# A change to a kernel

A Trainium2 kernel in Tile for eight cores. Each change is traced through the code before it is run; then its result is given, and at the end why.

## The inputs

From the reference program:

~~~python
kernel_name = 'mk_adj_resnorm_d4_adj_r2_f6f165'
~~~

The reference program's inputs, by name, type and shape, before any split over the cores:

~~~text
x: bfloat16 [4096, 128]
adj: bfloat16 [4096, 4096]
L0_gnn_W1: bfloat16 [128, 128]
L0_gnn_f1: bfloat16 [4096]
L0_gnn_W2: bfloat16 [128, 128]
L0_gnn_f2: bfloat16 [4096]
L1_gnn_beta: bfloat16 [1]
L2_gnn_W_msg: bfloat16 [128, 128]
L2_gnn_b_msg: bfloat16 [128]
L2_gnn_W_ih: bfloat16 [384, 128]
L2_gnn_W_hh: bfloat16 [384, 128]
L2_gnn_b_ih: bfloat16 [384]
L2_gnn_b_hh: bfloat16 [384]
L3_gnn_W_self: bfloat16 [128, 128]
L3_gnn_W_neigh: bfloat16 [128, 128]
~~~

## The kernel

This version passes the check below. Parts that the changes do not touch are left out, as marked.

~~~python
import concourse.bass as bass
from concourse import mybir
from concourse.replica_groups import CoreAddress, get_dma_mask_from_physical, logical_to_physical_core_id
F32 = mybir.dt.float32
BF16 = mybir.dt.bfloat16
ALU = mybir.AluOpType
ACT = mybir.ActivationFunctionType
ENG = mybir.EngineType
ROWS = ("core_a", "core_b", "hbm")
GROUP = [list(range(8))]
EPS = 1e-5
EPS_N = 1e-7 * EPS / (128.0 + 1e-7)
CHUNKS = ((0, 1), (1, 1), (2, 2))
OUTS = ((0, 2), (2, 1), (3, 1))
def input_shard_spec():
    return {
        "adj": (ROWS, None),
        "L0_gnn_f1": (ROWS,),
        "L0_gnn_f2": (ROWS,),
    }
def kernel(tc, ins, outs):
    nc = tc.nc
    x, adj, out = ins["x"], ins["adj"], outs[0]
    V, S, T, G = nc.vector, nc.scalar, nc.tensor, nc.gpsimd
# ... lines 25 to 28 left out
    ):
        ones = const.tile([128, 128], BF16, name="ones")
        V.memset(ones[:], 1.0)
        ident = const.tile([128, 128], BF16, name="ident")
        G.affine_select(out=ident[:], in_=ones[:], compare_op=ALU.is_equal, fill=0.0, base=0,
                        pattern=[[-1, 128]], channel_multiplier=1)
        epsc = const.tile([128, 1], F32, name="epsc")
        V.memset(epsc[:], EPS)
        mhalf = const.tile([128, 4], F32, name="mhalf")
        V.memset(mhalf[:], -0.5)
        adjn = const.tile([128, 8, 4, 512], BF16, name="adjn")
        xall = const.tile([128, 8, 4, 128], BF16, name="xall")
# ... lines 41 to 43 left out
        def load_w(eng, *ks):
            for k in ks:
                w[k] = const.tile([128, 128], BF16, name=k)
                eng.dma_start(out=w[k][:], in_=ins[k][:, :])
        f1 = const.tile([128, 4], BF16, name="f1")
        def load_adj(r, a=0, b=4):
            nc.sync.dma_start(out=adjn[:, r, a:b, :], in_=adjv[:, r, a:b, :])
        def load_x(r):
            nc.sync.dma_start(out=xall[:, r, :, :], in_=xv[:, r, :, :])
# ... lines 53 to 63 left out
        f2 = const.tile([128, 4], BF16, name="f2")
        nc.sync.dma_start(out=f2[:], in_=ins["L0_gnn_f2"][:].rearrange("(p t) -> p t", t=4))
        beta = const.tile([128, 1], BF16, name="beta")
        nc.sync.dma_start(out=beta[:], in_=ins["L1_gnn_beta"][:].unsqueeze(0).to_broadcast([128, 1]))
        for k in ("L2_gnn_W_ih", "L2_gnn_W_hh"):
            w[k] = const.tile([128, 3, 128], BF16, name=k)
# ... lines 70 to 72 left out
        xloc = const.tile([128, 4, 128], BF16, name="xloc")
        nc.sync.dma_start(out=xloc[:], in_=x[bass.ds(pid * 512, 512), :].rearrange("(p t) d -> p t d", t=4))
        bmsg = const.tile([128, 1], BF16, name="bmsg")
        nc.sync.dma_start(out=bmsg[:], in_=ins["L2_gnn_b_msg"][:].rearrange("(p o) -> p o", o=1))
        bih = const.tile([128, 3], BF16, name="bih")
        nc.sync.dma_start(out=bih[:], in_=ins["L2_gnn_b_ih"][:].rearrange("(g p) -> p g", p=128))
        bhh = const.tile([128, 3], BF16, name="bhh")
        nc.sync.dma_start(out=bhh[:], in_=ins["L2_gnn_b_hh"][:].rearrange("(g p) -> p g", p=128))
        brow = const.tile([128, 384], BF16, name="brow")
# ... lines 82 to 84 left out
        AT = const.tile([128, 8, 4, 512], BF16, name="AT")
        ET = const.tile([128, 8, 4, 512], BF16, name="ET")
        sets = []
        for k in range(3):
            sets.append([const.tile([128, 8, n * 130], BF16, name="g%d_%d" % (k, c)) for c, (_, n) in enumerate(CHUNKS)])
        names = {"s1": 0, "xw2": 1, "s2": 0, "xn": 1, "x1": 2, "x2": 0, "x3": 1, "fin": 2}
        wid = {n: (130 if n in ("x1", "xw2") else 128) for n in names}
        chs = {n: (OUTS if n == "fin" else CHUNKS) for n in names}
        gfull = {n: [sets[s][c] for c in range(3)] for n, s in names.items()}
        gat = {n: [gfull[n][c][:, :, 0:chs[n][c][1] * wid[n]] for c in range(3)] for n in names if n != "fin"}
        mine = {n: [const.tile([128, chs[n][c][1], wid[n]], BF16, name="m_%s%d" % (n, c)) for c in range(3)] for n in names}
        for n in ("s2", "x2", "x3"):
            mine[n] = [mine[n][c][:] for c in range(2)] + [mine[n][2][:, k:k + 1, :] for k in range(2)]
            gat[n] = gat[n][:2] + [gfull[n][2][:, :, k * 128:(k + 1) * 128] for k in range(2)]
        gfull["fin"] = [sets[2][2], sets[0][2], sets[0][2]]
        gat["fin"] = [sets[2][2][:, :, 0:256], sets[0][2][:, :, 0:128], sets[0][2][:, :, 128:256]]
        fin_sems = [4 * list(names).index("fin") + c for c in range(3)]
        for c in range(3):
            V.memset(mine["x1"][c][:, :, 128:130], 1.0)
            V.memset(mine["xw2"][c][:, :, 128:130], 1.0)
        cc_cm = tc.collective(replica_groups=GROUP, shared_outs=[g[:] for s in sets for g in s], sems=4 * len(names))
        cc = cc_cm.__enter__()
        order = list(names)
        def gather(n, c):
            sem = cc.sems[order.index(n) * 4 + c]
            inc = cc.remote_dma_broadcast_einops(gat[n][c], mine[n][c][:, :, :].rearrange("p t d -> p (t d)"),
                                                 remote_sem=sem, repeat="R p f -> S p R f")
            cc.wait_inc(sem, inc, acquire=[gat[n][c]])
        def xj(n, c, r, tt):
            wd = wid[n]
            return gfull[n][c][:, r, tt * wd:(tt + 1) * wd]
        plan = []
        def at(t, fn, *a):
            plan.append((t, len(plan), fn, a))
        def chain(t, steps):
            for d, fn in steps:
                at(t, fn)
                t += d + 0.2
            return t
        def put(t, steps):
            for o, fn in steps:
                at(t + o, fn)
        def run():
            for t, _, fn, a in sorted(plan, key=lambda e: e[:2]):
                fn(*a)
        def greedy(ops):
            end, free, left = {}, {}, dict(ops)
            while left:
                cand = []
                for n, (prio, eng, dur, deps, fn) in left.items():
                    if all(d in end for d in deps if isinstance(d, tuple)):
                        s = free.get(eng, 0.0)
                        for d in deps:
                            if not isinstance(d, tuple):
                                s = max(s, d)
                            elif ops[d][1] != eng:
                                s = max(s, end[d] + 0.2)
                            elif eng != "PE":
                                s = max(s, end[d] + 0.13)
                        cand.append((round(s, 3), prio, len(cand), n))
                assert cand, [(n, [d for d in e[3] if isinstance(d, tuple) and d not in end]) for n, e in list(left.items())[:4]]
                s, _, _, n = min(cand)
                _, eng, dur, _, fn = left.pop(n)
                if fn:
                    at(s, fn)
                end[n] = s + dur
                if eng:
                    free[eng] = s + dur
            return end
        pools = {}
        def open_pool(key, **kw):
            cm = tc.psum_pool(name=key, **kw)
            pools[key] = (cm, cm.__enter__())
        def close_pool(key):
            pools.pop(key)[0].__exit__(None, None, None)
        def bank(shape, dt, name):
            return pools["pp"][1].tile(shape, dt, name=name, tag="pp")
        ms = tc.manual_schedule(engines={ENG.PE, ENG.DVE, ENG.Activation, ENG.Pool})
        ms.__enter__()
        open_pool("pp", bufs=4)
        wtmp = const.tile([128, 4], BF16, name="wtmp")
        S.activation(wtmp[:], ones[:, 0:4], ACT.Exp)
        pwarm = bank([128, 512], F32, "pwarm")
        for k in range(23):
            T.matmul(pwarm[:, 0:128], ones[:], ones[:], start=True, stop=True)
        acc1 = [accp.tile([128, n * 128], F32, name="a%d" % c, tag="a%d" % c) for c, (_, n) in enumerate(CHUNKS)]
        amx = const.tile([128, 4, 512], BF16, name="amx")
        def load_tr(r, h):
            pt = bank([128, 4, 256], BF16, "pt")
            for t in range(2):
                for q in range(4):
                    T.transpose(pt[:, q, t * 128:(t + 1) * 128], adjn[:, r, 2 * h + t, q:512:4], ident[:])
            o = AT[:, r, :, h * 256:(h + 1) * 256]
            if h == 0:
                V.tensor_copy(o, pt[:])
            else:
                S.copy(o, pt[:])
        tr7 = {}
        def tr7_t(h, g):
            tr7[h, g] = pt = bank([128, 2, 256], BF16, "pt")
            for t in range(2):
                for q in range(2):
                    T.transpose(pt[:, q, t * 128:(t + 1) * 128], adjn[:, 7, 2 * h + t, 2 * g + q:512:4], ident[:])
        def tr7_c(h, g):
            (V.tensor_copy if g else S.copy)(AT[:, 7, 2 * g:2 * g + 2, h * 256:(h + 1) * 256], tr7[h, g][:])
        def max7(h):
            V.tensor_tensor(amx[:, 2 * h:2 * h + 2, :], amx[:, 2 * h:2 * h + 2, :], adjn[:, 7, 2 * h:2 * h + 2, :], ALU.max)
        def load_max(r):
            if r == 1:
                V.tensor_tensor(amx[:], adjn[:, 0, :, :], adjn[:, 1, :, :], ALU.max)
            elif r > 1:
                V.tensor_tensor(amx[:], amx[:], adjn[:, r, :, :], ALU.max)
        def load_mm(r, gs):
            for g in gs:
                t0, nt = CHUNKS[g]
                for t in range(4):
                    T.matmul(acc1[g][:], xall[:, r, t, :], AT[:, r, t, t0 * 128:(t0 + nt) * 128],
                             start=(r == 0 and t == 0), stop=(r == 7 and t == 3))
# ... lines 203 to 210 left out
        MM = 0.066
        def proj_chain(n, wt, c, accs, relu, scale):
            t0, nt = CHUNKS[c]
            h = {}
            def a():
                h["y"] = work.tile([128, nt * 128], BF16, name="yT%d" % c)
                if relu:
                    V.tensor_scalar(h["y"][:], accs[c][:], 0.0, None, ALU.max)
                elif c < 2:
                    S.copy(h["y"][:], accs[c][:])
                else:
                    V.tensor_copy(h["y"][:], accs[c][:])
            def b():
                h["p"] = bank([128, nt, 128], F32, "ps")
                for k in range(nt):
                    T.matmul(h["p"][:, k, :], h["y"][:, k * 128:(k + 1) * 128], wt[:], start=True, stop=True)
            def d():
                if scale is None:
                    V.tensor_copy(mine[n][c][:, :, 0:128], h["p"][:])
                else:
                    V.tensor_tensor(mine[n][c][:, :, 0:128], h["p"][:],
                                    scale[:, t0:t0 + nt].unsqueeze(2).to_broadcast([128, nt, 128]), ALU.mult)
                gather(n, c)
# ... lines 234 to 252 left out
        for t, (_, fn) in zip((2.55, 3.0, 3.35), pc):
            at(T1 + t, fn)
        def stage(n, natural, T0, posts, width=128, seeded=None, gaps=(0, 0), planned=False):
            accs = {}
            gs = [(t * 128, 128) for t in range(4)] if natural else [(t0 * 128, k * 128) for t0, k in CHUNKS]
            def mm(g, c, r, tt, st, sp):
                if g not in accs:
                    accs[g] = accp.tile([128, width if natural else gs[g][1]], F32, name="a%d" % g, tag="a%d" % g)
                if seeded and st:
                    seeded(g, accs)
                a = AT[:, r, CHUNKS[c][0] + tt, gs[g][0]:gs[g][0] + gs[g][1]]
                st = st and not seeded
                if natural:
                    T.matmul(accs[g][:], a, gfull[n][c][:, r, tt * wid[n]:tt * wid[n] + width], start=st, stop=sp)
                else:
                    T.matmul(accs[g][:], xj(n, c, r, tt), a, start=st, stop=sp)
# ... lines 269 to 283 left out
        def warm(t0, t1, every, pool, tag):
            h = {}
            def go():
                if not h:
                    h["t"] = pool().tile([128, 128], F32, name="wm", tag=tag)
                T.matmul(h["t"][:], ones[:], ones[:], start=True, stop=True)
            t = t0
            while t < t1:
                at(t, go)
                t += every
        am = const.tile([128, 4], BF16, name="am")
        amrow = const.tile([128, 512], BF16, name="amrow")
        bwrow = const.tile([128, 512], BF16, name="bwrow")
        bw = const.tile([128, 4], BF16, name="bw")
        hold = {}
        def spread(key, src, dst):
            def a():
                d = work.tile([128, 4, 128], BF16, name="dg")
                V.tensor_tensor(d[:], ident[:].unsqueeze(1).to_broadcast([128, 4, 128]),
                                src[:].unsqueeze(2).to_broadcast([128, 4, 128]), ALU.mult)
                hold[key] = d
            def b():
                hold[key, 1] = bank([128, 512], F32, "pr")
                T.matmul(hold[key, 1][:], ones[:], hold[key][:].rearrange("p t d -> p (t d)"), start=True, stop=True)
            def c():
                V.tensor_copy(dst[:], hold[key, 1][:])
            return [(0.4, a), (0.5, b), (0.4, c)]
        def rm1():
            V.tensor_tensor(amx[:, :, 0:256], amx[:, :, 0:256], amx[:, :, 256:512], ALU.max)
            V.tensor_tensor(amx[:, :, 0:128], amx[:, :, 0:128], amx[:, :, 128:256], ALU.max)
            V.tensor_reduce(am[:], amx[:, :, 0:128], mybir.AxisListType.X, ALU.max)
        f2f = const.tile([128, 4], F32, name="f2f")
        def bw1():
            V.tensor_copy(f2f[:], f2[:])
            c2 = work.tile([128, 4], F32, name="c2")
            V.tensor_scalar(c2[:], am[:], 1.0, 1e9, ALU.subtract, ALU.mult)
            V.tensor_tensor(c2[:], c2[:], c2[:], ALU.mult)
            b2 = work.tile([128, 3], F32, name="b2")
            V.tensor_copy(b2[:, 0:1], beta[:])
            V.tensor_scalar(b2[:, 1:2], beta[:], b2[:, 0:1], float(2.0 ** 50), ALU.mult, ALU.mult)
            V.tensor_scalar(b2[:, 2:3], beta[:], 1.0 / (128.0 + 1e-7), None, ALU.mult)
            V.tensor_scalar(b2[0:1, 0:1], beta[0:1, :], b2[0:1, 0:1], None, ALU.mult)
            V.tensor_scalar(big[:], b2[0:1, 0:1], 2500.0, None, ALU.is_gt)
            V.tensor_scalar(bw[:], c2[:], b2[:, 1:2], b2[:, 2:3], ALU.is_lt, ALU.mult)
        big = const.tile([1, 1], mybir.dt.int32, name="big")
        def load_big():
            hold["big"] = nc.values_load(big[0:1, 0:1], engines={ENG.PE, ENG.DVE, ENG.Activation, ENG.Pool, ENG.SP}, min_val=0, max_val=1)
        difs = {}
        def f_dif(r, h, eng):
            d = work.tile([128, 2, 512], BF16, name="dif", bufs=4)
            eng.tensor_tensor(d[:], AT[:, r, 2 * h:2 * h + 2, :], amrow[:].unsqueeze(1).to_broadcast([128, 2, 512]), ALU.subtract)
            difs[r, h] = d
        def f_exp(r, h):
            S.activation(ET[:, r, 2 * h:2 * h + 2, :], difs[r, h][:], ACT.Exp, scale=1e9)
        todo = [(r, h) for h in range(2) for r in range(8)]
        def exps(t, k, eng=V):
            for q in range(k):
                if todo:
                    rh = todo.pop(0)
                    at(t, f_dif, *rh, eng)
                    t += 0.65 if eng is V else 1.9
                    at(t + 0.15, f_exp, *rh)
        wT = const.tile([128, 7, 128], BF16, name="wT")
        bmsgf = const.tile([128, 1], F32, name="bmsgf")
        bin_ = const.tile([128, 1], F32, name="bin_")
        bhn = const.tile([128, 1], F32, name="bhn")
        cen = const.tile([128, 128], BF16, name="cen")
        wsi = const.tile([128, 2, 128], BF16, name="wsi")
        wq = const.tile([128, 2, 128], BF16, name="wq")
        w3h = const.tile([128, 384], BF16, name="w3h")
        w15 = const.tile([128, 384], BF16, name="w15")
        cw = const.tile([128, 128], BF16, name="cw")
        def gc1():
            pw = bank([128, 8, 128], BF16, "pw")
            T.transpose(pw[:, 0, :], w["L2_gnn_W_msg"][:], ident[:])
            for g in range(3):
                T.transpose(pw[:, 1 + g, :], w["L2_gnn_W_ih"][:, g, :], ident[:])
                T.transpose(pw[:, 4 + g, :], w["L2_gnn_W_hh"][:, g, :], ident[:])
            hold["pw"] = pw
        def gc1v():
            V.tensor_copy(wT[:], hold["pw"][:, 0:7, :])
            V.tensor_scalar(cen[:], ident[:], 1.0 / 128.0, None, ALU.subtract)
            V.tensor_copy(wsi[:, 0, :], w["L3_gnn_W_neigh"][:])
            V.tensor_tensor(wsi[:, 1, :], w["L3_gnn_W_self"][:], ident[:], ALU.add)
        def gc2a():
            hold["pq"] = bank([128, 2, 128], F32, "pq")
            for k in range(2):
                T.matmul(hold["pq"][:, k, :], wsi[:, k, :], cen[:], start=True, stop=True)
        def gc2b():
            V.tensor_copy(wq[:], hold["pq"][:])
        def gc2():
            hold["pc"] = pc = accp.tile([128, 4, 128], F32, name="pc", tag="a2")
            T.matmul(pc[:, 0, :], cen[:], ident[:], start=True, stop=True)
            for k in range(2):
                T.matmul(pc[:, 1 + k, :], wq[:, k, :], cen[:], start=True, stop=True)
            T.matmul(pc[:, 3, :], cen[:], wT[:, 0, :], start=True, stop=True)
        def gc3(k):
            pc = hold["pc"]
            if k < 2:
                V.tensor_scalar((w3h, w15)[k][:], pc[:, 0:3, :].rearrange("p a b -> p (a b)"), (0.5, 1.5)[k], None, ALU.mult)
            else:
                V.tensor_copy(cw[:], pc[:, 3, :])
        def gc4():
            V.tensor_copy(bmsgf[:], bmsg[:])
            V.tensor_copy(bin_[:], bih[:, 2:3])
            V.tensor_scalar(bhn[:], bhh[:, 2:3], 0.5, None, ALU.mult)
        rdeg = const.tile([128, 4], F32, name="rdeg")
        T2 = T1 + 2.65
# ... lines 392 to 394 left out
        exps(T2 + 4.1, 2)
        T3 = stage("s1", False, T2, lambda c, accs: proj_chain("xw2", w["L0_gnn_W2"], c, accs, True, None))
        def post3(t, accs):
            def a():
                V.tensor_scalar(mine["s2"][t][:, 0, :], accs[t][:, 0:128], f2f[:, t:t + 1], None, ALU.mult)
                gather("s2", t)
            def b():
                V.tensor_scalar(rdeg[:, t:t + 1], accs[t][:, 128:129], 1.0, None, ALU.max)
            return [(0.3, a), (0.1, b)]
        exps(T3 + 0.5, 2, G)
# ... lines 405 to 411 left out
        at(T3 + 7.6, gc4)
        T4 = stage("xw2", True, T3, post3, width=129)
        sp_bw = [fn for _, fn in spread("bw", bw, bwrow)]
        at(T4 - 1.6, sp_bw[0])
        at(T4 + 1.0, lambda: V.reciprocal(rdeg[:], rdeg[:]))
        qT = const.tile([128, 512], BF16, name="qT")
        def bn(z, key):
            hold[key, "st"] = work.tile([128, 6], F32, name="st", bufs=6)
            V.bn_stats(hold[key, "st"][:], z)
        def aggr(key):
            hold[key] = work.tile([128, 2], F32, name="mv", bufs=8)
            V.bn_aggr(hold[key][:], hold[key, "st"][:])
        def add_eps(o, key, eps):
            V.tensor_scalar(o, hold[key][:, 1:2], float(eps), None, ALU.add)
        def pow_(key, k):
            hold[key, "rs"] = work.tile([128, k], F32, name="rs%d" % k, bufs=6)
            G.tensor_tensor(hold[key, "rs"][:], hold[key, "ve"][:], mhalf[:, 0:k], ALU.pow)
        def ve(key, k):
            hold[key, "ve"] = work.tile([128, k], F32, name="ve%d" % k, bufs=6)
        def norm(o, z, key, r):
            V.tensor_scalar(o, z, hold[key][:, 0:1], r, ALU.subtract, ALU.mult)
        ops = {}
        TAG = (1, 0, 2, 3)
        def add(t, new):
            for n, (prio, eng, d, deps, fn) in new.items():
                ops[n, t] = (prio, eng, d, [(k, t) if isinstance(k, str) else k for k in deps], fn)
        acc4 = {}
        def mm4(g, c, r):
            if g not in acc4:
                acc4[g] = accp.tile([128, 128], F32, name="s4_%d" % g, tag="a%d" % g)
                T.matmul(acc4[g][:], ident[:], xloc[:, g, :], start=True, stop=False)
            T.matmul(acc4[g][:], AT[:, r, c, g * 128:(g + 1) * 128], xj("s2", min(c, 2), r, max(c - 2, 0)), start=False, stop=(c, r) == (3, 7))
        def post4(t):
            c = min(t, 2)
            k = t - CHUNKS[c][0]
            key = ("4", t)
            sl = slice(t * 128, (t + 1) * 128)
            h = {}
            def b():
                aggr(key)
                ve(key, 1)
                add_eps(hold[key, "ve"][:], key, EPS_N)
                ve(("4x", t), 1)
                add_eps(hold[("4x", t), "ve"][:], key, EPS)
            def d():
                h["xn"] = work.tile([128, 128], BF16, name="xn")
                norm(h["xn"][:], acc4[t][:], key, hold[key, "rs"][:])
            def e():
                if t < 2:
                    h["pt"] = bank([128, 128], BF16, "ptq")[:]
                else:
                    if t == 2:
                        hold["ptq"] = accp.tile([128, 2, 128], BF16, name="ptq23", tag="a1")
                    h["pt"] = hold["ptq"][:, t - 2, :]
                T.transpose(h["pt"], h["xn"][:], ident[:])
            def f():
                V.tensor_copy(mine["xn"][c][:, k, :], h["pt"])
                if t != 2:
                    gather("xn", c)
            def g():
                V.tensor_tensor(qT[:, sl], h["pt"], bwrow[:, sl], ALU.mult)
            def i():
                norm(mine["x1"][c][:, k, 0:128], acc4[t][:], key, hold[("4x", t), "rs"][:])
                if t != 2:
                    gather("x1", c)
            p = t - 300
            return {
                "bn4": (p, "DVE", 0.2, [("mm4", t, 3, 6)], lambda: bn(acc4[t][:], key)),
                "st4": (p, "DVE", 0.41, ["bn4"], b),
                "pow4": (p, "POOL", 0.5, ["st4"], lambda: pow_(key, 1)),
                "xn": (p, "DVE", 0.32, ["pow4"], d),
                "tr4": (p, "PE", 0.07, ["xn"] + ([("x1", 1)] if t > 1 else []), e),
                "cp4": (p, "DVE", 0.13, ["tr4"], f),
                "q4": (p, "DVE", 0.13, ["cp4", ("bwc",)], g),
                "pow4x": (p + 0.5, "POOL", 0.5, ["st4", "pow4", ("pow4", (1, 1, 3, 3)[t])], lambda: pow_(("4x", t), 1)),
                "x1": (p + 0.5, "DVE", 0.32, ["pow4x"], i),
            }
        ops["bwp",] = (-310, "PE", 0.25, [T4 + 0.3], sp_bw[1])
        ops["bwc",] = (-310, "DVE", 0.6, [("bwp",)], sp_bw[2])
        ops["gc2",] = (-60, "PE", 0.27, [("x1", 2), ("sc", 2)], gc2)
        for q in range(3):
            ops["gc3", q] = (-60, "DVE", (0.47, 0.47, 0.2)[q], [("gc2",) if not q else ("gc3", q - 1)], lambda q=q: gc3(q))
        for q, (r, h2) in enumerate(todo):
            ops["dif", q] = (-150 + q, "DVE", 0.6, [T4 + 0.5], lambda r=r, h2=h2: f_dif(r, h2, V))
            ops["ex", q] = (-150 + q, "ACT", 0.95, [("dif", q)], lambda r=r, h2=h2: f_exp(r, h2))
        nex = len(todo)
        s2t = (T4 - 1.2, T4 - 0.1, T4 + 1.2, T4 + 2.2)
        for g in range(4):
            add(g, post4(g))
            for c in range(4):
                for r in range(0, 8, 2):
                    ops["mm4", g, c, r] = (g - 240, "PE", 2 * MM + (MM if (c, r) == (0, 0) else 0), [T4] + ([("mm4", g, c, r - 2)] if r else [s2t[c]] + ([("mm4", g, c - 1, 6)] if c else [])),
                                           lambda g=g, c=c, r=r: (mm4(g, c, r), mm4(g, c, r + 1)))
        for c in range(3):
            t = (0, 1, 3)[c]
            ops["axn", c] = (0, None, 1.1, [("cp4", t)], None)
            ops["ax1", c] = (0, None, 1.1, [("x1", t)], None)
        att_cm = tc.sbuf_pool(name="att", bufs=3)
        def open_att():
            close_pool("pp")
            open_pool("sps", bufs=2, reuse_waits="tile")
            pools["att"] = (att_cm, att_cm.__enter__())
        oacc = {}
        def open_o(t):
            if t < 2:
                o = accp.tile([128, 2, 129], F32, name="o01", tag="a0")
                oacc[0], oacc[1] = o[:, 0, :], o[:, 1, :]
            else:
                oacc[t] = accp.tile([128, 129], F32, name="o%d" % t, tag="a%d" % t)
        sf = const.tile([128, 512], F32, name="sf")
        mk = const.tile([128, 512], F32, name="mk")
        pb = const.tile([128, 512], BF16, name="pb")
        ptb = const.tile([128, 512], BF16, name="ptb")
        mx = const.tile([128, 8], F32, name="mx")
        fsum = const.tile([128, 129], F32, name="fsum")
        fall = const.tile([128, 4, 129], BF16, name="fall")
        G.memset(fall[:], 0.0)
        def fallback():
            fs = accp.tile([128, 512], F32, name="fs", tag="a2")
            fo = accp.tile([128, 129], F32, name="fo", tag="a3")
            big = hold["big"]
            def masked(lhs, rhs, a):
                for q in range(len(rhs)):
                    n = 512 // len(rhs)
                    T.matmul(fs[:, q * n:(q + 1) * n], lhs, rhs[q], start=True, stop=True)
                V.tensor_scalar(mk[:].rearrange("p (a b) -> p a b", a=4), a, 1.0, 1e9, ALU.subtract, ALU.mult)
                V.tensor_tensor(sf[:], fs[:], mk[:], ALU.add)
            with tc.If(big != 0):
                with tc.For_i(0, 4) as t:
                    q = qT[:, bass.ds(t * 128, 128)]
                    for k in range(8):
                        c, r = k // 2, 4 * (k % 2)
                        o = max(c - 2, 0) * 128
                        masked(q, [gfull["xn"][min(c, 2)][:, r:r + 4, o:o + 128]], adjn[:, r:r + 4, bass.ds(t, 1), c:512:4].rearrange("p a o b -> p (a o) b"))
                        V.tensor_reduce(mx[:, k:k + 1], sf[:], mybir.AxisListType.X, ALU.max)
                    V.tensor_reduce(mx[:, 0:1], mx[:], mybir.AxisListType.X, ALU.max)
                    V.tensor_scalar(mx[:, 1:2], mx[:, 0:1], -1.0, None, ALU.mult)
                    V.memset(fsum[:], 0.0)
                    for k in range(8):
                        c, r = k // 2, 4 * (k % 2)
                        o = max(c - 2, 0)
                        masked(q, [gfull["xn"][min(c, 2)][:, r:r + 4, o * 128:o * 128 + 128]], adjn[:, r:r + 4, bass.ds(t, 1), c:512:4].rearrange("p a o b -> p (a o) b"))
                        S.activation(pb[:], sf[:], ACT.Exp, bias=mx[:, 1:2])
                        for a in range(4):
                            T.matmul(fs[:, a * 128:(a + 1) * 128], pb[:, a * 128:(a + 1) * 128], ident[:], start=True, stop=True)
                        V.tensor_copy(ptb[:], fs[:])
                        for a in range(4):
                            T.matmul(fo[:], ptb[:, a * 128:(a + 1) * 128], gfull["x1"][min(c, 2)][:, r + a, o * 130:o * 130 + 129], start=a == 0, stop=a == 3)
                        V.tensor_tensor(fsum[:], fo[:], fsum[:], ALU.add)
                    V.reciprocal(mx[:, 0:1], fsum[:, 128:129])
                    V.tensor_scalar(fall[:, bass.ds(t, 1), 0:129].rearrange("p o d -> p (o d)"), fsum[:], mx[:, 0:1], None, ALU.mult)
                V.memset(ET[:], 0.0)
                V.memset(qT[:], 0.0)
                for k in Ps:
                    if k not in summed:
                        V.memset(Ps[k][:], 0.0)
                for t in range(2):
                    if t == 0:
                        T.matmul(oacc[t][:, :], ident[:], ET[:, 0, 0, 0:129], start=False, stop=True)
                    T.matmul(oacc[t][:, :], ident[:], fall[:, t, :], start=t == 0, stop=False)
        units = []
        for half in range(2):
            for c in range(2):
                for r in (0, 4):
                    units.append((half * 256, 2, [(c, r + q, 0) for q in range(4)]))
            if half == 0:
                for r in (0, 2, 4, 6):
                    units.append((0, 2, [(2, r + q // 2, q % 2) for q in range(4)]))
        for t in (2, 3):
            for r in (0, 4):
                units.append((t * 128, 1, [(2, r + q // 2, q % 2) for q in range(8)]))
        nu = len(units)
        Ps = {}
        def scores(k):
            if k == 0:
                open_att()
            i0, nt, bl = units[k]
            sp = pools["sps"][1].tile([128, len(bl), nt * 128], F32, name="sp", tag="sp")
            for q, (c, r, tt) in enumerate(bl):
                T.matmul(sp[:, q, :], xj("xn", c, r, tt), qT[:, i0:i0 + nt * 128], start=True, stop=True)
            Ps[k] = sp
        def expo(k):
            i0, nt, bl = units[k]
            e = pools["att"][1].tile([128, len(bl), nt * 128], BF16, name="e")
            S.activation(e[:], Ps[k][:], ACT.Exp)
            Ps[k] = e
        def mask(k):
            i0, nt, bl = units[k]
            e = Ps[k]
            P = pools["att"][1].tile([128, len(bl), nt * 128], BF16, name="P")
            c, r, _ = bl[0]
            if c < 2:
                V.tensor_tensor(P[:], e[:], ET[:, r:r + 4, c, i0:i0 + nt * 128], ALU.mult)
            else:
                V.tensor_tensor(P[:].rearrange("p (a b) i -> p a b i", b=2), e[:].rearrange("p (a b) i -> p a b i", b=2),
                                ET[:, r:r + len(bl) // 2, 2:4, i0:i0 + nt * 128], ALU.mult)
            Ps[k] = P
        first = [True] * 4
        summed = set()
        def pv_mm(k):
            summed.add(k)
            i0, nt, bl = units[k]
            for t in range(i0 // 128, i0 // 128 + nt):
                lastu = max(q for q in range(nu) if units[q][0] <= t * 128 < units[q][0] + units[q][1] * 128)
                o = t * 128 - i0
                if t not in oacc:
                    open_o(t)
                    if t > 1:
                        T.matmul(oacc[t][:, :], ident[:], fall[:, t, :], start=True, stop=False)
                        first[t] = False
                for q, (c, r, tt) in enumerate(bl):
                    T.matmul(oacc[t][:, :], Ps[k][:, q, o:o + 128], gfull["x1"][c][:, r, tt * 130:tt * 130 + 129],
                             start=first[t] and t != 1, stop=(k == lastu and q == len(bl) - 1 and t != 0))
                    first[t] = False
        at(T4 + 1.5, load_big)
        for k, (i0, nt, bl) in enumerate(units):
            c = bl[0][0]
            need = [("axn", c)] + [("q4", t) for t in range(i0 // 128, i0 // 128 + nt)]
            ops["sc", k] = (k - 100 if k else -250, "PE", 0.53, need + ([("exp", k - 2)] if k > 1 else []), lambda k=k: scores(k))
            ops["exp", k] = (k - 100, "ACT", 0.92, [("sc", k)] + ([("mask", k - 3)] if k > 2 else []), lambda k=k: expo(k))
            ops["mask", k] = (k - 100, "DVE", 0.6, [("exp", k)] + [("ex", q) for q in range(nex)][:nex if c == 2 or True else 0] + ([("apv", k - 3)] if k > 2 else []), lambda k=k: mask(k))
            ops["apv", k] = (k - 102.5, "PE", 0.53, [("mask", k), ("ax1", c)] + ([("gc3", 2)] if k == 8 else []), lambda k=k: pv_mm(k))
        x2T = const.tile([128, 512], BF16, name="x2T")
        def post5(t):
            ts = (t,)
            key = ("5", t)
            zs = {}
            def a(t):
                zs[t] = work.tile([128, 128], BF16, name="z5", bufs=4)
                zs[t, 1] = work.tile([128, 1], F32, name="rz", bufs=4)
                V.reciprocal(zs[t, 1][:], oacc[t][:, 128:129])
            def b(t):
                c = min(t, 2)
                V.scalar_tensor_tensor(zs[t][:], oacc[t][:, 0:128], zs[t, 1][:], mine["x1"][c][:, t - CHUNKS[c][0], 0:128], ALU.mult, ALU.add)
            def d(k):
                ve(key, 1)
                add_eps(hold[key, "ve"][:, k:k + 1], ("5", ts[k], 1), EPS)
            def e(k):
                t = ts[k]
                zs[t, 2] = work.tile([128, 128], BF16, name="x2n", bufs=3)
                norm(zs[t, 2][:], zs[t][:], ("5", t, 1), hold[key, "rs"][:, k:k + 1])
            def zt(t):
                zs[t, 3] = scratch(t, BF16, "zt")
                T.transpose(zs[t, 3][:], zs[t][:], ident[:])
            def zc(t):
                zs[t, 4] = work.tile([128, 128], BF16, name="zT", bufs=3)
                (V.tensor_copy if t < 2 else S.copy)(zs[t, 4][:], zs[t, 3][:])
            def px(t):
                zs[t, 5] = scratch(t, F32, "px")
                T.matmul(zs[t, 5][:], zs[t, 4][:], cw[:], start=True, stop=True)
            def j(t):
                V.tensor_scalar(mine["x2"][t][:, 0, :], zs[t, 5][:], hold[key, "rs"][:, ts.index(t):ts.index(t) + 1], None, ALU.mult)
                gather("x2", t)
            def xt(t):
                zs[t, 6] = scratch(t, BF16, "xt")
                T.transpose(zs[t, 6][:], zs[t, 2][:], ident[:])
            def xc(t):
                V.tensor_copy(x2T[:, t * 128:(t + 1) * 128], zs[t, 6][:])
            def stats():
                aggr(("5", t, 1))
                d(0)
            p, p2 = (t - 3, t - 2.5) if t > 1 else (t - 50, t - 50)
            c_eng, c_dur = ("ACT", 0.25) if t > 1 else ("DVE", 0.13)
            return {
                "a": (p, "DVE", 0.07, [("apv", (7, 7, 13, 15)[t])], lambda: a(t)),
                "b": (p, "DVE", 0.26, ["a"], lambda: b(t)),
                "zt": (p, "PE", 0.07, ["b"], lambda: zt(t)),
                "zc": (p, c_eng, c_dur, ["zt"], lambda: zc(t)),
                "px": (p, "PE", 0.07, ["zc"], lambda: px(t)),
                "bn": (p, "DVE", 0.2, ["b"], lambda: bn(zs[t][:], ("5", t, 1))),
                "stats": (p, "DVE", 0.33, ["bn"], stats),
                "pow5": (p, "POOL", 0.5, ["stats"], lambda: pow_(key, 1)),
                "j": (p, "DVE", 0.2, ["px", "pow5"], lambda: j(t)),
                "arr": (p, None, 1.1, ["j"], None),
                "xn5": (p2, "DVE", 0.13, ["pow5"], lambda: e(0)),
                "xt": (p2, "PE", 0.07, ["xn5", ("close",)] if t > 1 else ["xn5", "j"], lambda: xt(t)),
                "xc": (p2, "DVE", 0.13, ["xt"], lambda: xc(t)),
            }
        def scratch(t, dt, name):
            return bank([128, 128], dt, name) if t > 1 and name == "xt" else accp.tile([128, 128], dt, name="%s%d" % (name, t), tag="a%d" % TAG[t])
        def close_att():
            close_pool("sps")
            open_pool("pp", bufs=4, reuse_waits="tile")
        ops["close",] = (0, None, 0, [("exp", nu - 1)], close_att)
        hn = const.tile([128, 512], BF16, name="hn")
        def prep6(t):
            sl = slice(t * 128, (t + 1) * 128)
            h = {}
            def a():
                h["ph"] = bank([128, 128], F32, "ph")
                T.matmul(h["ph"][:], wT[:, 6, :], x2T[:, sl], start=True, stop=True)
            def b():
                S.activation(hn[:, sl], h["ph"][:], ACT.Identity, scale=0.5, bias=bhn[:])
            return {"ph": (t, "PE", 0.07, ["xc", ("close",)], a), "hn": (t, "ACT", 0.25, ["ph"], b)}
        s3 = const.tile([128, 4, 128], F32, name="s3")
        acc6 = {}
        def mm6(g, c, r):
            if g not in acc6:
                acc6[g] = accp.tile([128, 128], F32, name="s6_%d" % g, tag="a%d" % TAG[g])
            T.matmul(acc6[g][:], xj("x2", min(c, 2), r, max(c - 2, 0)), AT[:, r, c, g * 128:(g + 1) * 128], start=(c, r) == (0, 0), stop=(c, r) == (3, 7))
        def gru(t):
            sl = slice(t * 128, (t + 1) * 128)
            h = {}
            def wt(key, dt):
                h[key] = work.tile([128, 128], dt, name=key, bufs=3)
                return h[key]
            def relu():
                S.activation(wt("msg", BF16)[:], acc6[t][:], ACT.Relu, bias=bmsgf[:])
            def pre():
                h["p"] = accp.tile([128, 3, 128], F32, name="gates%d" % t, tag="a%d" % TAG[t - 1]) if 0 < t < 3 else bank([128, 3, 128], F32, "gates")
                h["z3"] = bank([128, 384], F32, "z3")
                T.matmul(h["z3"][:], x2T[:, sl], w15[:], start=True, stop=False)
                for g in range(2):
                    T.matmul(h["p"][:, g, :], wT[:, 4 + g, :], x2T[:, sl], start=(g == 0), stop=False)
                    T.matmul(h["p"][:, g, :], brow[:, g * 128:(g + 1) * 128], ones[:], start=False, stop=False)
            def rz():
                for g in range(2):
                    T.matmul(h["p"][:, g, :], wT[:, 1 + g, :], h["msg"][:], start=False, stop=(g == 1))
            def trz():
                h["trz"] = work.tile([128, 2, 128], BF16, name="trz", bufs=3)
                S.activation(h["trz"][:], h["p"][:, 0:2, :], ACT.Tanh, scale=0.5)
            def v():
                V.tensor_tensor(wt("v", BF16)[:], h["trz"][:, 0, :], hn[:, sl], ALU.mult)
            def pv():
                T.matmul(h["p"][:, 2, :], wT[:, 3, :], h["msg"][:], start=True, stop=False)
                T.matmul(h["p"][:, 2, :], ident[:], hn[:, sl], start=False, stop=False)
                T.matmul(h["p"][:, 2, :], ident[:], h["v"][:], start=False, stop=True)
            def ozg():
                G.tensor_tensor(wt("u", BF16)[:], h["trz"][:, 1, :], x2T[:, sl], ALU.mult)
                G.tensor_scalar(wt("oz", BF16)[:], h["trz"][:, 1, :], -1.0, 1.0, ALU.mult, ALU.add)
            def nt():
                S.activation(wt("nT", BF16)[:], h["p"][:, 2, :], ACT.Tanh, bias=bin_[:])
            def z3g():
                T.matmul(h["z3"][:], h["u"][:], w3h[:], start=False, stop=False)
            def et():
                V.tensor_tensor(wt("eT", BF16)[:], h["oz"][:], h["nT"][:], ALU.mult)
            def z3e():
                T.matmul(h["z3"][:], h["eT"][:], w3h[:], start=False, stop=True)
            def var():
                bn(h["z3"][:, 0:128], ("6", t))
            def var2():
                aggr(("6", t))
                ve(("6", t), 1)
                add_eps(hold[("6", t), "ve"][:], ("6", t), EPS)
            def x3():
                V.tensor_scalar(mine["x3"][t][:, 0, :], h["z3"][:, 128:256], hold[("6", t), "rs"][:], None, ALU.mult)
                gather("x3", t)
            def st():
                S.activation(s3[:, t, :], h["z3"][:, 256:384], ACT.Copy, scale=hold[("6", t), "rs"][:])
            return {
                "relu": (t, "ACT", 0.25, [("mm", t, 3, 6)], relu),
                "pre": (t, "PE", 0.46, ([("relu", t - 1)] if t else [("close",)]) + ["xc"], pre),
                "rz": (t, "PE", 0.13, ["relu", "pre"], rz),
                "trz": (t, "ACT", 0.27, ["rz"], trz),
                "v": (t, "DVE", 0.13, ["trz", "hn"], v),
                "ozg": (t, "POOL", 0.64, ["trz"], ozg),
                "pv": (t, "PE", 0.2, ["v", "trz"], pv),
                "nt": (t, "ACT", 0.25, ["pv"], nt),
                "z3g": (t, "PE", 0.2, ["ozg"], z3g),
                "et": (t, "DVE", 0.13, ["ozg", "nt"], et),
                "z3e": (t, "PE", 0.2, ["et", "z3g"], z3e),
                "var": (t, "DVE", 0.2, ["z3e"], var),
                "var2": (t, "DVE", 0.4, ["var"], var2),
                "pow": (t, "POOL", 0.5, ["var2"], lambda: pow_(("6", t), 1)),
                "x3": (t, "DVE", 0.26, ["pow"], x3),
                "st": (t, "ACT", 0.25, ["x3"], st),
            }
        for t in range(4):
            add(t, post5(t))
        for t in range(4):
            add(t, prep6(t))
            add(t, gru(t))
        for g in range(4):
            for c in range(4):
                for r in range(0, 8, 2):
                    ops["mm", g, c, r] = (g - 0.9, "PE", 2 * MM, ([("mm", g, c, r - 2)] if r else [("mm", g, c - 1, 6)] if c else [("px", g), ("xt", g), ("xc", g)] if g < 2 else [("j", g)]) + [("arr", c)],
                                          lambda g=g, c=c, r=r: (mm6(g, c, r), mm6(g, c, r + 1)))
        outv = out[:, :].rearrange("(r p t) d -> p r t d", p=128, t=4)
        acc7 = {}
        def mm7(g, c, r):
            if g not in acc7:
                acc7[g] = accp.tile([128, 128], F32, name="s7_%d" % g, tag="a%d" % TAG[g])
            T.matmul(acc7[g][:], AT[:, r, c, g * 128:(g + 1) * 128], xj("x3", min(c, 2), r, max(c - 2, 0)), start=(c, r) == (0, 0), stop=(c, r) == (3, 7))
        def post7(t):
            c = max(t - 1, 0)
            h = {}
            def a():
                h["z"] = work.tile([128, 128], F32, name="z", bufs=4)
                V.scalar_tensor_tensor(h["z"][:], acc7[t][:], rdeg[:, t:t + 1], s3[:, t, :], ALU.mult, ALU.add)
            def d():
                h["sq"] = work.tile([128, 128], F32, name="sq", bufs=2)
                ve(("7", t), 1)
                V.tensor_tensor_reduce(h["sq"][:], h["z"][:], h["z"][:], 1.0 / 128.0, EPS, ALU.mult, ALU.add, hold[("7", t), "ve"][:])
            def f():
                S.activation(mine["fin"][c][:, t - OUTS[c][0], :], h["z"][:], ACT.Copy, scale=hold[("7", t), "rs"][:])
            return {
                "z7": (t + 10, "DVE", 0.26, [("mm7", t, 3, 6), "st"], a),
                "sq7": (t + 10, "DVE", 0.26, ["z7"], d),
                "pow7": (t + 10, "POOL", 0.5, ["sq7"], lambda: pow_(("7", t), 1)),
                "fin": (t + 10, "ACT", 0.25, ["pow7"], f),
            }
        for t in range(4):
            add(t, post7(t))
            ops["arr3", t] = (0, None, 1.1, [("x3", t)], None)
        for g in range(4):
            for c in range(4):
                for r in range(0, 8, 2):
                    ops["mm7", g, c, r] = (g + 10, "PE", 2 * MM, [("mm7", g, c, r - 2)] if r else [("arr3", c), ("mm7", g, c - 1, 6) if c else ("nt", g + 1) if g < 2 else ("relu", g)],
                                           lambda g=g, c=c, r=r: (mm7(g, c, r), mm7(g, c, r + 1)))
        E6 = greedy(ops)
        FB = max(E6["sc", 5], E6["x1", 3], E6["gc3", 2]) + 0.01
        assert FB < min(E6["apv", 7], E6["apv", 8])
        at(FB, fallback)
        def send(cs):
            for arm in tc.SwitchCoreId([ENG.Pool], n=512):
                rank = arm.logical % 8
                phys = [logical_to_physical_core_id(arm.logical - rank + r, arm.node_id_4) for r in range(8)]
                masks = [get_dma_mask_from_physical(p, phys[0]) for p in phys]
                first = CoreAddress.from_physical(phys[0])
                for c in cs:
                    sem = cc.sems[fin_sems[c]]
                    cc.remote_dma(gat["fin"][c][:, rank, :], mine["fin"][c][:, :, :].rearrange("p t d -> p (t d)"), remote_sem=sem,
                                  pid=first.pnc, routing_id=first.rid, dma_engine_mask=masks[rank])
                    if rank == 0:
                        cc.wait_inc(sem, sum(m.bit_count() for m in masks), acquire=[gat["fin"][c]])
        at(max(E6["fin", 0], E6["fin", 1]) - 0.24, send, (0,))
        run()
        send((1, 2))
        with tc.If(pid == 0):
            for c in range(2):
                nc.sync.dma_start(out=outv[:, :, 2 * c:2 * c + 2, :],
                                  in_=gfull["fin"][c][:, :, 0:256].rearrange("p r (t d) -> p r t d", d=128))
        ms.__exit__(None, None, None)
        pools["att"][0].__exit__(None, None, None)
        cc_cm.__exit__(None, None, None)
        close_pool("pp")
~~~

## The check

Each version is built for the chip and then run in the instruction-level simulator with its race detector on. The run must end, and the outputs must be finite and agree with the reference within bounds. A version can fail by a data race, a semaphore race, a deadlock, NaN or inf, wrong values, a read of memory that it has not written, or a refusal by the build. The simulator fills memory that was never written with NaN and refuses most reads of bytes that still belong to an earlier tile. Tile gives a tile its slot at its first write; tiles of one tag take their slots in the order in which the code first writes them, while other ready work may be reordered; a deadlock over slots is found when the kernel is built.

## Change 1, to the kernel above

~~~diff
--- before.py
+++ after.py
@@ -93,15 +93,15 @@
         gfull = {n: [sets[s][c] for c in range(3)] for n, s in names.items()}
         gat = {n: [gfull[n][c][:, :, 0:chs[n][c][1] * wid[n]] for c in range(3)] for n in names if n != "fin"}
         mine = {n: [const.tile([128, chs[n][c][1], wid[n]], BF16, name="m_%s%d" % (n, c)) for c in range(3)] for n in names}
-        for n in ("s2", "x2", "x3"):
+        for c in range(3):
+            V.memset(mine["x1"][c][:, :, 128:130], 1.0)
+            V.memset(mine["xw2"][c][:, :, 128:130], 1.0)
+        for n in ("s2", "xn", "x1", "x2", "x3"):
             mine[n] = [mine[n][c][:] for c in range(2)] + [mine[n][2][:, k:k + 1, :] for k in range(2)]
-            gat[n] = gat[n][:2] + [gfull[n][2][:, :, k * 128:(k + 1) * 128] for k in range(2)]
+            gat[n] = gat[n][:2] + [gfull[n][2][:, :, k * wid[n]:(k + 1) * wid[n]] for k in range(2)]
         gfull["fin"] = [sets[2][2], sets[0][2], sets[0][2]]
         gat["fin"] = [sets[2][2][:, :, 0:256], sets[0][2][:, :, 0:128], sets[0][2][:, :, 128:256]]
         fin_sems = [4 * list(names).index("fin") + c for c in range(3)]
-        for c in range(3):
-            V.memset(mine["x1"][c][:, :, 128:130], 1.0)
-            V.memset(mine["xw2"][c][:, :, 128:130], 1.0)
         cc_cm = tc.collective(replica_groups=GROUP, shared_outs=[g[:] for s in sets for g in s], sems=4 * len(names))
         cc = cc_cm.__enter__()
         order = list(names)
@@ -442,8 +442,6 @@
                 T.matmul(acc4[g][:], ident[:], xloc[:, g, :], start=True, stop=False)
             T.matmul(acc4[g][:], AT[:, r, c, g * 128:(g + 1) * 128], xj("s2", min(c, 2), r, max(c - 2, 0)), start=False, stop=(c, r) == (3, 7))
         def post4(t):
-            c = min(t, 2)
-            k = t - CHUNKS[c][0]
             key = ("4", t)
             sl = slice(t * 128, (t + 1) * 128)
             h = {}
@@ -465,15 +463,13 @@
                     h["pt"] = hold["ptq"][:, t - 2, :]
                 T.transpose(h["pt"], h["xn"][:], ident[:])
             def f():
-                V.tensor_copy(mine["xn"][c][:, k, :], h["pt"])
-                if t != 2:
-                    gather("xn", c)
+                V.tensor_copy(mine["xn"][t][:, 0, :], h["pt"])
+                gather("xn", t)
             def g():
                 V.tensor_tensor(qT[:, sl], h["pt"], bwrow[:, sl], ALU.mult)
             def i():
-                norm(mine["x1"][c][:, k, 0:128], acc4[t][:], key, hold[("4x", t), "rs"][:])
-                if t != 2:
-                    gather("x1", c)
+                norm(mine["x1"][t][:, 0, 0:128], acc4[t][:], key, hold[("4x", t), "rs"][:])
+                gather("x1", t)
             p = t - 300
             return {
                 "bn4": (p, "DVE", 0.2, [("mm4", t, 3, 6)], lambda: bn(acc4[t][:], key)),
@@ -484,7 +480,7 @@
                 "cp4": (p, "DVE", 0.13, ["tr4"], f),
                 "q4": (p, "DVE", 0.13, ["cp4", ("bwc",)], g),
                 "pow4x": (p + 0.5, "POOL", 0.5, ["st4", "pow4", ("pow4", (1, 1, 3, 3)[t])], lambda: pow_(("4x", t), 1)),
-                "x1": (p + 0.5, "DVE", 0.32, ["pow4x"], i),
+                "x1": (p + 0.5 if t < 2 else t - 98.0, "DVE", 0.32, ["pow4x"], i),
             }
         ops["bwp",] = (-310, "PE", 0.25, [T4 + 0.3], sp_bw[1])
         ops["bwc",] = (-310, "DVE", 0.6, [("bwp",)], sp_bw[2])
@@ -502,10 +498,9 @@
                 for r in range(0, 8, 2):
                     ops["mm4", g, c, r] = (g - 240, "PE", 2 * MM + (MM if (c, r) == (0, 0) else 0), [T4] + ([("mm4", g, c, r - 2)] if r else [s2t[c]] + ([("mm4", g, c - 1, 6)] if c else [])),
                                            lambda g=g, c=c, r=r: (mm4(g, c, r), mm4(g, c, r + 1)))
-        for c in range(3):
-            t = (0, 1, 3)[c]
-            ops["axn", c] = (0, None, 1.1, [("cp4", t)], None)
-            ops["ax1", c] = (0, None, 1.1, [("x1", t)], None)
+        for t in range(4):
+            ops["axn", t] = (0, None, 1.3, [("cp4", t)], None)
+            ops["ax1", t] = (0, None, 1.3, [("x1", t)], None)
         att_cm = tc.sbuf_pool(name="att", bufs=3)
         def open_att():
             close_pool("pp")
@@ -575,8 +570,9 @@
                 for r in (0, 4):
                     units.append((half * 256, 2, [(c, r + q, 0) for q in range(4)]))
             if half == 0:
-                for r in (0, 2, 4, 6):
-                    units.append((0, 2, [(2, r + q // 2, q % 2) for q in range(4)]))
+                for tt in range(2):
+                    for r in (0, 4):
+                        units.append((0, 2, [(2, r + q, tt) for q in range(4)]))
         for t in (2, 3):
             for r in (0, 4):
                 units.append((t * 128, 1, [(2, r + q // 2, q % 2) for q in range(8)]))
@@ -599,9 +595,9 @@
             i0, nt, bl = units[k]
             e = Ps[k]
             P = pools["att"][1].tile([128, len(bl), nt * 128], BF16, name="P")
-            c, r, _ = bl[0]
-            if c < 2:
-                V.tensor_tensor(P[:], e[:], ET[:, r:r + 4, c, i0:i0 + nt * 128], ALU.mult)
+            c, r, tt = bl[0]
+            if nt > 1:
+                V.tensor_tensor(P[:], e[:], ET[:, r:r + 4, c + tt, i0:i0 + nt * 128], ALU.mult)
             else:
                 V.tensor_tensor(P[:].rearrange("p (a b) i -> p a b i", b=2), e[:].rearrange("p (a b) i -> p a b i", b=2),
                                 ET[:, r:r + len(bl) // 2, 2:4, i0:i0 + nt * 128], ALU.mult)
@@ -625,12 +621,12 @@
                     first[t] = False
         at(T4 + 1.5, load_big)
         for k, (i0, nt, bl) in enumerate(units):
-            c = bl[0][0]
-            need = [("axn", c)] + [("q4", t) for t in range(i0 // 128, i0 // 128 + nt)]
+            cs = sorted({c + tt for c, r, tt in bl})
+            need = [("axn", c) for c in cs] + [("q4", t) for t in range(i0 // 128, i0 // 128 + nt)]
             ops["sc", k] = (k - 100 if k else -250, "PE", 0.53, need + ([("exp", k - 2)] if k > 1 else []), lambda k=k: scores(k))
             ops["exp", k] = (k - 100, "ACT", 0.92, [("sc", k)] + ([("mask", k - 3)] if k > 2 else []), lambda k=k: expo(k))
-            ops["mask", k] = (k - 100, "DVE", 0.6, [("exp", k)] + [("ex", q) for q in range(nex)][:nex if c == 2 or True else 0] + ([("apv", k - 3)] if k > 2 else []), lambda k=k: mask(k))
-            ops["apv", k] = (k - 102.5, "PE", 0.53, [("mask", k), ("ax1", c)] + ([("gc3", 2)] if k == 8 else []), lambda k=k: pv_mm(k))
+            ops["mask", k] = (k - 100, "DVE", 0.6, [("exp", k)] + [("ex", q) for q in range(nex)] + ([("apv", k - 3)] if k > 2 else []), lambda k=k: mask(k))
+            ops["apv", k] = (k - 102.5, "PE", 0.53, [("mask", k)] + [("ax1", c) for c in cs] + ([("gc3", 2), ("x1", 3), ("sc", 6)] if k in (7, 8) else []), lambda k=k: pv_mm(k))
         x2T = const.tile([128, 512], BF16, name="x2T")
         def post5(t):
             ts = (t,)
@@ -642,7 +638,7 @@
                 V.reciprocal(zs[t, 1][:], oacc[t][:, 128:129])
             def b(t):
                 c = min(t, 2)
-                V.scalar_tensor_tensor(zs[t][:], oacc[t][:, 0:128], zs[t, 1][:], mine["x1"][c][:, t - CHUNKS[c][0], 0:128], ALU.mult, ALU.add)
+                V.scalar_tensor_tensor(zs[t][:], oacc[t][:, 0:128], zs[t, 1][:], mine["x1"][t][:, 0, 0:128], ALU.mult, ALU.add)
             def d(k):
                 ve(key, 1)
                 add_eps(hold[key, "ve"][:, k:k + 1], ("5", ts[k], 1), EPS)
@@ -819,7 +815,7 @@
                     ops["mm7", g, c, r] = (g + 10, "PE", 2 * MM, [("mm7", g, c, r - 2)] if r else [("arr3", c), ("mm7", g, c - 1, 6) if c else ("nt", g + 1) if g < 2 else ("relu", g)],
                                            lambda g=g, c=c, r=r: (mm7(g, c, r), mm7(g, c, r + 1)))
         E6 = greedy(ops)
-        FB = max(E6["sc", 5], E6["x1", 3], E6["gc3", 2]) + 0.01
+        FB = max(E6["sc", 6], E6["x1", 3], E6["gc3", 2]) + 0.01
         assert FB < min(E6["apv", 7], E6["apv", 8])
         at(FB, fallback)
         def send(cs):
~~~

### Trace

1. The hunks in order:
 - Setup: the memsets of `mine["x1"]` and `mine["xw2"]` move up. `xn` and `x1` join the list split into four pieces, and the piece stride becomes `wid[n]`.
 - `post4`: `c` and `k` go. `f` and `i` write `mine[...][t][:, 0, ...]` and gather for every t, so semaphore index 3 of `xn` and `x1` comes into use.
 - `x1` priority: t = 2, 3 drop from about -297 to -96, -95.
 - `axn`/`ax1`: four keys of 1.3 instead of three of 1.1.
 - `units` 4–7: one `tt` and four ranks each, instead of two ranks and both halves.
 - `mask`: the branch is on `nt`, with ET index `c + tt`.
 - Dependencies: `cs` replaces `c`; `apv` 7 gains `gc3` 2, `x1` 3 and `sc` 6, and `apv` 8, which had `gc3` 2, gains `x1` 3 and `sc` 6.
 - `post5` `b` reads `mine["x1"][t][:, 0, 0:128]`.
 - `FB` uses `sc` 6.

2. Setup. At the memsets `mine["x1"]` is still three tiles of [128, n, 130], so `[:, :, 128:130]` covers both halves of the third tile. `mine["x1"][2]` and `[3]` then become slices 0:1 and 1:2 of that tile. Columns 128:130 of all pieces hold 1.0 before any gather. `norm` writes only 0:128. The never-written question closes here.

3. Destinations. `g2_2` has 260 elements per rank. `x1` pieces are 0:130 and 130:260. The reader takes `tt * 130 : tt * 130 + 129`, so tt=1 reads 130:259. `xn` pieces are 0:128 and 128:256, read by `xj` at `tt * 128`. The fallback reads `o = max(c - 2, 0) * 128` for `xn` and `o * 130` for `x1`. All three agree with the senders.

4. Semaphores. `order.index(n) * 4 + c` gives 12..15 for `xn`, 16..19 for `x1`, 20..23 for `x2`; `fin_sems` are 28..30; 32 are allocated. Each printed gather takes its own index once, so no wait can be filled by another piece's increments.

5. Can an earlier send overwrite what a peer still reads? `xn` lands on set 1, which held `xw2`. A core sends `xn` t only after `acc4[t]`, which takes `s2` pieces 0..3 of all ranks; a peer's `s2` t follows its own `xw2` accumulation for t. All four pieces therefore mean that peer's reads of `xw2` are done, even for `xn` 0. `x1` is the first user of set 2.

6. `x2` lands on set 0, over `s2`. `x2` 0 follows `apv` 7. Units 0..7 consume `x1` pieces 0, 1, 2 and 3 of every rank, and each `x1` t follows the peer's complete `acc4[t]`. All `s2` reads are thus over. `x3` over `xn` needs all four `x2` pieces, and `x2` 3 follows `apv` 15, hence every score of that peer. These orders survive the split.

7. Units by hand. Units 0–3: c = 0, 1 with r = 0, 4. Units 4, 5: (2, 0..3, 0), (2, 4..7, 0). Units 6, 7: the same ranks with tt=1. Units 8–11: tiles 2, 3 with c = 0, 1. Units 12–15: `nt` = 1, eight blocks. There are still 16, and each (c, r, tt) occurs once per target tile. For unit 6, `mask` takes ET[:, 0:4, 3, 0:256] against P [128, 4, 256], and q matches rank q. For units 12–15, `nt` = 1 takes the paired form with ET[:, r:r+4, 2:4]. Values and shapes match. `sp` remains 4 × 256 fp32 = 4 KiB, two banks, and two buffers take four.

8. `cs` for unit 4 is {2}, for unit 6 {3}, for unit 12 {2, 3}. Those keys exist in `axn` and `ax1`. Nothing printed still asks for the old three-chunk meaning.

9. Does the fallback land between the right units? `plan` sorts by start time while `E6` holds ends, so the assertion alone does not prove that `apv` 7 starts after `FB`. By dependencies: `apv` 7 starts at least 0.2 after `x1` 3 and `gc3` 2, both on DVE, against 0.01 for `FB`. For `sc` 6 there is no PE margin, but `apv` 7 waits for `mask` 7, `exp` 7 and `sc` 7. `sc` 6 and 7 share `axn` 3; `sc` 6 needs only `exp` 4 and has the smaller priority, so it goes first. `apv` 8 waits for `mask` 8, `exp` 8, `sc` 8, `exp` 6, `sc` 6. Both start well after `FB`.

10. Is `oacc[0]` open at `FB`, since the fallback indexes it? `sc` 6 needs `exp` 4, which needs `mask` 1. `apv` 0 needs `mask` 0 and `ax1` 0; `x1` 0 keeps priority -299.5 and `apv` 0 has -102.5. `mask` 1 plus the 0.92 `exp` come after `mask` 0, so `apv` 0 is placed earlier, provided `x1` 0 comes early as its priority asks. The exact times depend on `T4`, whose computation is partly left out.

11. The fallback's clearing: `fall[:, 0]` with `start` clears the bank of `o01`, and `fall[:, 1]` then overwrites, as the Trainium skill's PSUM page states for clear bits. Units already summed are discarded; later ones get zeros through `ET`, `qT` or `Ps`. If `apv` 6 comes after `FB`, its `Ps` is zeroed, or passes exp(0) times a zero ET. `xn` piece 3 was gathered before `sc` 6 and `x1` 3 before `FB`, so the fallback reads arrived data.

12. Later `x1` 2 and 3 and the slots. `acc4[2]` keeps a2 until `x1` 2, and `gc2` names ("x1", 2) before `pc`. `acc4[3]` keeps a3 until `x1` 3, and `fo` comes at `FB`, after it. `fs` follows `pc`, read by `gc3` 2 before `FB`; `open_o(2)` and `open_o(3)` come at `apv` 8. `rs1` has six buffers: the eight of stage 4 reuse those freed by early `xn`, and stage 5's first comes after `apv` 7, which waits for `x1` 3. `mv` has eight, four in use. No tag waits for a later reader on its own queue.

13. Could `apv` 8 precede `apv` 6, as `ax1` 3 ends 1.5 after `x1` 3? Yes, but it writes a2 and a3, while `o01` is in a0. `mask` 9 names `apv` 6 before the P slot is reused. For `o01`, `apv` 7 needs `mask` 7 and ranks behind 5 and 6, so the stop for t = 1 stays last. No new dependency forms a cycle: `sc` 6 leads to `exp` 4 and `mask` 1, and `x1` 3 to `pow4x`.

14. `sc` 0 still closes `pp`; it needs `q4` 0 and 1, so the two `ptq` banks and the `bw` broadcast precede it, and tiles 2 and 3 use a1. Sending `x1` 2 while `x1` 3 writes the other half of the same tile touches disjoint columns, the pattern `s2` uses.

15. Weighing: no step leads to a failure. The riskiest new access is the fallback's read of piece 3 and of `oacc[0]` around `FB`; `FB = max(E6["sc", 6], ...)` and the new `apv` dependencies close it. Residual doubt lies in the greedy times. The version is expected to pass.

Verdict before the run: it passes the check (chance of passing: 82 in 100).

### Result

The version deadlocked.

~~~text
concourse.bass_interp.DeadlockException: Deadlock detected!
Tile fs_1368 (needed by I-1370, BassTileConditionalBlock from kernel.py::534) is waiting for a slot of tag 'a2' of pool 'accp' (bufs=1); all of that tag's slots are held by o2_1346.
If the tiles on a line above must be live at the same time, raise bufs= for their tag or give some of them another tag.
Core 0, ins I-1542, InstMatmult from kernel.py::619 deadlocked waiting for instruction I-1534, InstMemset from kernel.py::562 to complete in instruction I-1542
Core 0, ins I-1542, InstMatmult from kernel.py::619 deadlocked waiting for instruction I-1540, InstMatmult from kernel.py::566 to start in instruction I-1542
Core 0, ins I-1542, InstMatmult from kernel.py::619 deadlocked waiting for instruction I-1541, InstMatmult from kernel.py::566 to start in instruction I-1542
Core 0, ins I-1542, InstMatmult from kernel.py::619 deadlocked waiting for instruction I-1370, BassTileConditionalBlock from kernel.py::534 to start in instruction I-1542
Core 0, ins I-1543, InstMatmult from kernel.py::619 deadlocked waiting for instruction I-1534, InstMemset from kernel.py::562 to complete in instruction I-1543
Core 0, ins I-1543, InstMatmult from kernel.py::619 deadlocked waiting for instruction I-1542, InstMatmult from kernel.py::619 to start in instruction I-1543
Core 0, ins I-1544, InstMatmult from kernel.py::619 deadlocked waiting for instruction I-1543, InstMatmult fr
~~~

## Trying a fix

The message says that `fs` of the fallback waits for tag `a2`, held by `o2`; both share one slot. So some unit for tiles 2 and 3 called `open_o(2)` before `FB`, while `o2` itself still had matmuls due after the conditional block. `apv` 8 cannot: it starts 0.2 after `gc3` 2 and `x1` 3. `apv` 10 and 11 follow `apv` 7 and 8 through their masks. `apv` 9 names only `mask` 9 and `ax1` 0; `mask` 9 leads through `apv` 6 to `sc` 6 and `x1` 3, never to `gc3` 2, whose priority is -60. The change's late `x1` 2 delays `gc2` and likely set this off. The repair must order every `apv` from 7 after all terms of `FB`, and the assertion must cover them. The message is cut.

~~~diff
--- before.py
+++ after.py
@@ -627,5 +627,5 @@
             ops["exp", k] = (k - 100, "ACT", 0.92, [("sc", k)] + ([("mask", k - 3)] if k > 2 else []), lambda k=k: expo(k))
             ops["mask", k] = (k - 100, "DVE", 0.6, [("exp", k)] + [("ex", q) for q in range(nex)] + ([("apv", k - 3)] if k > 2 else []), lambda k=k: mask(k))
-            ops["apv", k] = (k - 102.5, "PE", 0.53, [("mask", k)] + [("ax1", c) for c in cs] + ([("gc3", 2), ("x1", 3), ("sc", 6)] if k in (7, 8) else []), lambda k=k: pv_mm(k))
+            ops["apv", k] = (k - 102.5, "PE", 0.53, [("mask", k)] + [("ax1", c) for c in cs] + ([("gc3", 2), ("x1", 3), ("sc", 6)] if k > 6 else []), lambda k=k: pv_mm(k))
         x2T = const.tile([128, 512], BF16, name="x2T")
         def post5(t):
@@ -817,5 +817,5 @@
         E6 = greedy(ops)
         FB = max(E6["sc", 6], E6["x1", 3], E6["gc3", 2]) + 0.01
-        assert FB < min(E6["apv", 7], E6["apv", 8])
+        assert FB < min(E6["apv", k] for k in range(7, nu))
         at(FB, fallback)
         def send(cs):
~~~

With `gc3` 2 named by `apv` 9, no unit that opens `o2` or `o3` starts before `FB`, so `pc`, `fs` and `o2` take `a2` in that order. No cycle arises, since `gc3` 2 needs only `gc2`, `x1` 2 and `sc` 2. No tile or byte is added. The remaining risk is a shifted order among later units or a second fault that the deadlock hid, such as a race around the split pieces; neither is visible in the printed dependencies. Chance of passing: 77 in 100.

The patched version passed the check.

The pass confirms that ordering the units from 7 on behind the terms of `FB` removes the deadlock; the printed dependencies leave `apv` 9 as the only unit that can open `o2` first before `FB`, but no run isolates it or the late `x1` 2, and the patched version was not run on a chip. The patch cures the fault for the check. The edge that matters is `gc3` 2 on `apv` 9; on 10 to 15 the added names repeat orders already there. It gives up running `apv` 9 before `gc3` 2. The wider assertion compares ends, not starts, so it only guards.

## Why change 1 failed

A one-slot tag goes to its tiles in the order in which the code first writes them. `open_o(t)` runs for whichever unit the greedy order places first, so each unit that may open `o2` must be placed after the fallback, which needs the same slot for `fs`. That slot rule is the check's own. The earlier passing kernel gave `apv` 9 no `gc3` edge either; with `x1` 2 and 3 near -297, timing alone likely protected it.

On a chip. The build stops while the instructions are being ordered, so no program exists and nothing reaches a chip.

The trace in hindsight. Step 12 went wrong: "`open_o(2)` and `open_o(3)` come at `apv` 8". It assumed that units run in index order. The same step's "No tag waits for a later reader on its own queue" is false too: `fs` waits in a2 for `o2`, whose remaining matmuls stand behind the fallback on PE. Step 11's "Units already summed are discarded" holds only for `o01`: the fallback clears `oacc[0]` and `oacc[1]`, so a unit 9 already summed into `o2` would have stayed in the sum.

Step 9 tested only the two units in `assert FB < min(E6["apv", 7], E6["apv", 8])`. Asking the same of unit 9 would have shown the gap, as its two dependencies do not lead to `gc3` 2. Unit 12 rests on unit 9, since `mask` 12 names `apv` 9.

Step 13 came close, naming `mask` 9 and `apv` 6, but asked only about the P slot. Its claim that no new dependency forms a cycle looked at `ops` edges and left out the slot wait of `fs` behind `o2`. Step 15's "no step leads to a failure" rests on these steps; the risk it names, the fallback's reads around `FB`, was not the one that struck.

To carry over. When a priority-driven schedule fixes the emission order and a one-slot tag is opened lazily, check every unit that could be first to open it against the block that needs the slot, not just the lowest-numbered unit, especially after a change delays what that one waits for.
